# A change to a kernel

A Trainium2 kernel in raw Bass. Each change is traced through the code before it is run; then its result is given, and at the end why.

## The inputs

From the reference program:

~~~python
kernel_name = 'mk_conv_preact_d2_conv_nchw512_1294a0'
~~~

The reference program's inputs, by name, type and shape:

~~~text
x: float32 [2, 512, 64, 64]
L0_conv_ln_w: float32 [512]
L0_conv_ln_b: float32 [512]
L0_conv_in_proj_w: float32 [2048, 512]
L0_conv_conv_w: float32 [1024, 4]
L0_conv_conv_b: float32 [1024]
L0_conv_x_proj_w: float32 [64, 1024]
L0_conv_dt_proj_w: float32 [1024, 32]
L0_conv_dt_proj_b: float32 [1024]
L0_conv_A_log: float32 [1024, 16]
L0_conv_D_skip: float32 [1024]
L0_conv_out_proj_w: float32 [512, 1024]
L1_conv_m: float32 [1024, 512]
~~~

## The kernel

This version passes the check below. Parts that the changes do not touch are left out, as marked.

~~~python
from contextlib import ExitStack
import concourse.bass as bass
from concourse import mybir
F32 = mybir.dt.float32
F32R = mybir.dt.float32r
U32 = mybir.dt.uint32
ALU = mybir.AluOpType
ACT = mybir.ActivationFunctionType
AXX = mybir.AxisListType.X
P = 128
NB = 2
L = 64 * 64
T = 512
NJ = L // T
NG = NB * NJ
# ... lines 16 to 18 left out
KD = DI // P
NS = 16
# ... lines 21 to 30 left out
DELTA, DU, U, Z = range(4)
# ... lines 32 to 34 left out
    def sb(self, name, shape, dt=F32):
        return self.ctx.enter_context(self.nc.sbuf_tensor(f"{self.tag}_{name}", shape, dt))
    def ps(self, name, shape, dt=F32):
        return self.ctx.enter_context(self.nc.psum_tensor(f"{self.tag}_{name}", shape, dt))
    def sem(self, name):
        return self.ctx.enter_context(self.nc.semaphore(f"{self.tag}_{name}"))
# ... lines 41 to 44 left out
def group_params(nc, tag, keep, stats, scale, shift, early=()):
# ... lines 46 to 53 left out
        ps = w.ps("ps", [P, 2, T])
# ... lines 55 to 91 left out
def setup(nc, keep, d):
    with ExitStack() as ctx:
# ... lines 94 to 139 left out
        def _(pe):
            pe.wait_ge(norm_w, 32)
            pe.wait_ge(weights, 16)
            for m in range(2 * KD):
                for k in range(KC):
                    last = nc.tensor.matmul(bias_ps[:, m:m + 1], wf[:, k, m * P:(m + 1) * P], lnb[:, k:k + 1],
# ... lines 146 to 148 left out
        def _(dve):
# ... lines 150 to 157 left out
            with dve.Fori(0, NB * KC // 4) as i:
                for s in range(4):
                    dve.wait_ge(x_tile[s], 16 * i + 16)
                    for j in range(NJ):
                        last = nc.vector.bn_stats(keep.stats[:, 4 * i + s, j, :], xt[:, s, j * T:(j + 1) * T])
# ... lines 163 to 169 left out
def front(nc, keep, d):
    RING = 4
    ORDER = [("x", 0)] + [("d", m) for m in range(4)] + [("z", 0), ("x", 1), ("z", 1), ("x", 2), ("z", 2)]
    ORDER += [("d", m) for m in range(4, KD)] + [(what, m) for m in range(3, KD) for what in "xz"]
    AT = {what: i for i, what in enumerate(ORDER)}
# ... lines 175 to 178 left out
    with ExitStack() as ctx:
# ... lines 180 to 188 left out
        delta = w.sb("delta", [P, KD, T])
        du = w.sb("du", [P, KD, T])
# ... lines 191 to 193 left out
        half = w.sb("half", [P, 2, T])
# ... lines 195 to 320 left out
        def _(act):
# ... lines 322 to 361 left out
            def exp(g, h):
                rows = slice(4 * h, 4 * h + 4)
                act.wait_ge(s_ab, KD * g + KD + 4 * h + 4)
                nc.scalar.activation(e[:, rows, :], e[:, rows, :], ACT.Exp, scale=-1.0).then_inc(s_e, 1)
            def log(g, h):
                rows = slice(4 * h, 4 * h + 4)
# ... lines 368 to 409 left out
            act.sem_inc(s_out, KD)
            act.sem_inc(s_u, 2)
            act.sem_inc(s_z, 4)
            act.sem_inc(s_dt, 1)
            act.sem_inc(s_ab, KD)
# ... lines 415 to 425 left out
        def _(pe):
            def mean(g):
                pe.wait_ge(s_pre, 2 * g + 1)
                pe.wait_ge(s_rs, g + 1)
                nc.tensor.matmul(st_ps[:], keep.mean_w[:], half[:, 0, :], start=True, stop=True).then_inc(s_mu, 1)
            def var(g):
                pe.wait_ge(s_pre, 2 * g + 2)
                nc.tensor.matmul(st_ps[:], keep.mean_w[:], half[:, 0, :], start=True, stop=True).then_inc(s_var, 1)
            def bank_free(g, kind, m, lacks=()):
                at = AT[kind, m] - RING
# ... lines 436 to 439 left out
                past, n = ORDER[at]
# ... lines 441 to 448 left out
            def project(g, kind, m, first=False):
                col = (m if kind == "x" else KD + m) * P
                bank_free(g, kind, m, NO_DT if first else ())
                for k in range(KC):
                    if (kind, m) == ("x", 0):
                        pe.wait_ge(s_xh, KC * g + k + 1)
                        pe.wait_ge(s_xl, KC * g + k + 1)
                    last = split_matmul(nc, mm[:, AT[kind, m] % RING, :], [part[:, k, col:col + P] for part in keep.w_in],
                                        [part[:, k, :] for part in xn], k == 0, k == KC - 1)
                last.then_inc(s_mm, 5 if first and (kind, m) in (("z", 0), ("z", 2)) else 1)
# ... lines 459 to 465 left out
            def project_x(g):
                pe.wait_ge(s_dt, g + 1)
                for m in range(KD):
                    pe.wait_ge(s_u, KD * g + m + 1 + 2)
                    last = nc.tensor.matmul(xd_ps[:], keep.w_xp[:, m, :], u[:, m, :], start=(m == 0), stop=(m == KD - 1))
                last.then_inc(s_xd, 1)
            def main(b, j, after, first):
# ... lines 473 to 479 left out
                project(g, "z", 0, first)
                project(g, "x", 1, first)
                project(g, "z", 1, first)
                project(g, "x", 2, first)
                if after(1):
                    mean(g + 1)
                project(g, "z", 2, first)
                if not first:
                    project_dt(g - 1, 4, KD)
                for m in range(3, KD):
                    project(g, "x", m, first)
                    project(g, "z", m, first)
                    if m == 4 and after(1):
                        var(g + 1)
            pe.sem_inc(s_var, 1)
# ... lines 495 to 502 left out
        def _(dve):
# ... lines 504 to 509 left out
            dve.sem_inc(s_rs, 1)
            dve.sem_inc(s_rl, KD)
            dve.sem_inc(s_cv, 4)
            def over_blocks(t):
                return t[:].rearrange("p (k t) -> p k t", k=1).broadcast_to([P, KC, T])
            def add_blocks(t, n):
                nc.vector.tensor_tensor(half[:], t[:, 0:2, :], t[:, 2:4, :], ALU.add).then_inc(s_half, 1)
                dve.wait_ge(s_half, n + 1)
                nc.vector.tensor_tensor(half[:, 0, :], half[:, 0, :], half[:, 1, :], ALU.add).then_inc(s_pre, 1)
            def norm_v(b, g):
                dve.wait_ge(s_x, 16 * g + 16)
                for k in range(KC):
                    c = b * KC + k
                    nc.vector.tensor_scalar(v[:, k, :], v[:, k, :], keep.scale[:, c:c + 1], keep.shift[:, c:c + 1],
                                            ALU.mult, ALU.add).then_inc(s_v, 1)
# ... lines 525 to 537 left out
            def normalise(g):
                dve.wait_ge(s_rs, g + 2)
                nc.vector.tensor_tensor(v[:], v[:], over_blocks(rs), ALU.mult).then_inc(s_xn, 1)
            def split(g, before=None):
                dve.wait_ge(s_xn, g + 1)
                if before is not None:
                    dve.wait_ge(s_mm, count(before, "z", KD - 1))
# ... lines 545 to 550 left out
            def conv(g, m):
# ... lines 552 to 556 left out
                nc.vector.tensor_scalar(acc[:, m % 2, :], xr[:, slot, 0:T], keep.conv_w[:, m, 0:1],
                                        keep.conv_b[:, m:m + 1], ALU.mult, ALU.add).then_inc(s_cs, 1)
                for i in range(1, TAPS):
                    dve.wait_ge(s_cs, 3 * n + i)
                    last = nc.vector.scalar_tensor_tensor(acc[:, m % 2, :], xr[:, slot, i:i + T], keep.conv_w[:, m, i:i + 1],
                                                          acc[:, m % 2, :], ALU.mult, ALU.add)
                    last.then_inc(s_cs if i < TAPS - 1 else s_cv, 1)
            def positive(g, m):
# ... lines 565 to 568 left out
                nc.vector.tensor_scalar(delta[:, m, :], mm[:, AT["d", m] % RING, :], 0.0, None, ALU.max).then_inc(s_rl, 1)
            def rounded(g, h):
                dve.wait_ge(s_e, 2 * g + h + 1)
                dve.wait_ge(s_c1, KD * g + 4 * h + 4)
                nc.vector.tensor_scalar(r[:], e[:, 4 * h:4 * h + 4, :], 1.0, -1.0, ALU.add, ALU.add).then_inc(s_r, 1)
            def main(b, j, after, first):
                g = b * NJ + j
# ... lines 576 to 598 left out
                    invert(g + 1)
                conv(g, 5)
                if after(1):
                    normalise(g + 1)
                conv(g, 6)
                conv(g, 7)
                if after(1):
                    split(g + 1, g)
            norm_v(0, 0)
            add_values(0)
            centre(0)
            add_squares(0)
            invert(0)
            normalise(0)
            split(0)
            chunks(dve, main)
            for m in range(KD):
                positive(NG - 1, m)
            rounded(NG - 1, 0)
            rounded(NG - 1, 1)
def scan(nc, keep, d):
# ... lines 620 to 663 stand in the diff
        s_dut = w.sem("dut_kept")
        s_bt = w.sem("b_turned")
# ... lines 666 to 698 stand in the diff
            for b in range(NB):
                if before:
                    before(b)
                body(b, 0, 0, [(b - 1, NJ - 1), (b - 1, NJ - 2)] if b else [], True)
                body(b, 1, 1, [(b, 0), (b - 1, NJ - 1)] if b else [(b, 0)], True)
                with eng.Fori(1, NJ // 2 - (b == NB - 1)) as jj:
                    for u in range(2):
                        j = 2 * jj + u
                        body(b, j, u, [(b, j - 1), (b, j - 2)], True)
                if b == NB - 1:
                    body(b, NJ - 2, 0, [(b, NJ - 3), (b, NJ - 4)], True)
# ... lines 710 to 725 stand in the diff
                    sp.dma_start(c_rep[HALF * c:HALF * c + HALF, 2 * q:2 * q + 2],
                                 rows[c].broadcast_to([HALF, 2, T])).then_inc(s_c[q], 16)
# ... lines 728 to 738 stand in the diff
                sp.dma_start(x_res[:, m % 2, :], x_view[b, j][:, m, :]).then_inc(s_x[m % 2], 16)
            def x1_out(g, m):
                sp.wait_ge(s_res, KC * g + m + 1)
                sp.dma_start(d.x1[g][:, m, :], x_res[:, m % 2, :]).then_inc(st_x1[m % 2], 16)
            def body(b, j, u, past, more):
# ... lines 744 to 767 stand in the diff
                        x_in(*past[0], 1)
                    if i in (3, 5) and past:
                        x1_out(g - 1, (i - 3) // 2)
                        x_in(*past[0], (i + 1) // 2)
# ... lines 772 to 792 stand in the diff
            x1_out(NG - 1, 0)
            x_in(NB - 1, NJ - 1, 2)
            x1_out(NG - 1, 1)
            x_in(NB - 1, NJ - 1, 3)
            x1_out(NG - 1, 2)
            x1_out(NG - 1, 3)
            for s in st_x1:
# ... lines 800 to 1075 stand in the diff
                nc.vector.bn_stats(keep.stats[:, b * KC + m, j, :], x_res[:, m % 2, :]).then_inc(s_res, 1)
            def body(b, j, u, past, more):
                g = b * NJ + j
# ... lines 1079 to 1098 stand in the diff
            for m in range(KC):
                statistics(NB - 1, NJ - 1, m)
            dve.wait_ge(s_res, KC * NG)
def memory_setup(nc, keep, d):
    with ExitStack() as ctx:
        w = Place(nc, ctx, "ms")
        mn = w.sb("mn", [P, KK, DIM])
        sq = w.sb("sq", [P, DIM])
        norm = w.sb("norm", [P, KK])
        tr = w.ps("tr", [P, 4, T])
        s_sq = w.sem("squares")
        s_root = w.sem("root")
        step = w.sem("step")
        s_mn = w.sem("scaled")
        s_tr = w.sem("transposed")
        s_hi = w.sem("high")
        s_lo = w.sem("low")
        block = ctx.enter_context(nc.Block())
        HALVES = [(c, f) for c in range(KC) for f in range(KM // T)]
        PER = T // P
        @block.scalar
        def _(act):
# ... lines 1121 to 1127 left out
            for n, (c, f) in enumerate(HALVES):
                act.wait_ge(s_tr, n + 1)
                nc.scalar.activation(keep.mt[0][:, c, f * T:(f + 1) * T], tr[:, n % 4, :], ACT.Copy).then_inc(s_hi, 1)
        @block.tensor
        def _(pe):
            pe.sem_inc(s_lo, 4)
            pe.wait_ge(s_mn, KK)
            for n, (c, f) in enumerate(HALVES):
                pe.wait_ge(s_lo, n + 1)
                for i in range(PER):
                    last = nc.tensor.transpose(tr[:, n % 4, i * P:(i + 1) * P], mn[:, f * PER + i, c * P:(c + 1) * P],
                                               keep.ident[:])
                last.then_inc(s_tr, 1)
        @block.vector
        def _(dve):
# ... lines 1143 to 1147 left out
            for k in range(KK):
                nc.vector.tensor_scalar(mn[:, k, :], keep.m[:, k, :], norm[:, k:k + 1], None, ALU.mult).then_inc(s_mn, 1)
            for n, (c, f) in enumerate(HALVES):
                cols = slice(f * T, (f + 1) * T)
# ... lines 1152 to 1156 left out
def assign(nc, keep, d):
    SUMS = (0, 2, 4, 6, KK)
    TT = T // P
    with ExitStack() as ctx:
# ... lines 1161 to 1177 left out
        sc_ps = w.ps("sc_ps", [P, 2, KM])
        tr_ps = w.ps("tr_ps", [P, 2, T])
        sum_ps = w.ps("sum_ps", [P, 2, T])
# ... lines 1181 to 1209 left out
        def chunks(eng, main):
            def pair(b, i, fixed):
                for u in range(2):
                    g = b * NJ + 2 * i + u
                    if fixed:
                        main(g, u, g // 2, lambda n: (g + n) // NJ if g + n < NG else None, g == 0)
                    else:
                        main(g, u, b * (NJ // 2) + i, lambda n: b, False)
            for b in range(NB):
# ... lines 1219 to 1221 left out
                with eng.Fori(head, NJ // 2 - 1) as i:
                    pair(b, i, False)
                pair(b, NJ // 2 - 1, True)
        @block.sync
        def _(sp):
# ... lines 1227 to 1238 left out
            for u in range(2):
                sp.sem_inc(st_e[u], 16)
# ... lines 1241 to 1245 left out
        def _(pool):
            nc.gpsimd.memset(keep.count[:], 0.0).then_inc(s_zc, 1)
            pool.wait_ge(s_zc, 1)
            def main(g, u, i, after, first):
                for s in range(TT):
# ... lines 1251 to 1253 left out
                    nc.gpsimd.tensor_tensor(keep.count[:], keep.count[:], oh[:, u, s, :].bitcast(F32),
                                            ALU.add).then_inc(s_ct, 1)
            pool.sem_inc(s_ct, TT + 1)
# ... lines 1257 to 1259 left out
        def _(act):
            def norm_v(b, g):
                act.wait_ge(s_x, 16 * g + 16)
                for k in range(KC):
                    c = b * KC + k
                    last = nc.scalar.activation(v[:, k, :], v[:, k, :], ACT.Identity,
                                                bias=keep.shift[:, c:c + 1], scale=keep.scale[:, c:c + 1])
                last.then_inc(s_v, 1)
            def split(g):
                act.wait_ge(s_v, g + 1)
                act.wait_ge(s_sc, TT * g + 1)
                nc.scalar.activation(vp[0][:], v[:], ACT.Copy).then_inc(s_vh, 1)
            def tokens(g, u, s):
# ... lines 1273 to 1275 left out
                nc.scalar.activation(xt[0][:, u, s, :], tr_ps[:, s % 2, :], ACT.Copy).then_inc(s_xh, 1)
                act.wait_ge(s_ss, TT * g + s + 1)
                nc.scalar.activation(sq[:], tr_ps[:, s % 2, :], ACT.Square, accum_out=ss[:, s:s + 1]).then_inc(s_ss, 1)
            def exp(g, s):
# ... lines 1280 to 1282 left out
                nc.scalar.activation(e[:, s % 2, :], sc_ps[:, s % 2, :], ACT.Exp, bias=nb[:, s:s + 1],
                                     scale=rn[:, s:s + 1], accum_out=es[:, s:s + 1]).then_inc(s_ex, 1)
            def turned(g, u, i, s):
                if s == 0:
                    act.wait_ge(st_e[u], 16 * i + 16)
                for f in range(2):
                    act.wait_ge(s_tt, 2 * TT * g + 2 * s + f + 1 + 2 * TT)
                    nc.scalar.activation(et[:, u, 4 * f:4 * f + 4, s * P:(s + 1) * P],
                                         tr_ps[:, f, :].rearrange("p (k t) -> p k t", t=P), ACT.Copy).then_inc(s_et, 1)
# ... lines 1292 to 1315 left out
        def _(pe):
            def turn_tokens(g, s):
# ... lines 1318 to 1321 left out
                for k in range(KC):
                    last = nc.tensor.transpose(tr_ps[:, s % 2, k * P:(k + 1) * P], v[:, k, s * P:(s + 1) * P],
                                               keep.ident[:])
                last.then_inc(s_vt, 1)
            def turn_exp(g, s, tokens_before=None):
                pe.wait_ge(s_en, TT * g + s + 1)
                for f in range(2):
# ... lines 1329 to 1331 left out
                    for i in range(4):
                        k = 4 * f + i
                        last = nc.tensor.transpose(tr_ps[:, f, i * P:(i + 1) * P], e[:, s % 2, k * P:(k + 1) * P],
                                                   keep.ident[:])
                    last.then_inc(s_tt, 1)
            def sums(g, u, k):
# ... lines 1338 to 1340 left out
                for s in range(TT):
                    for part in xt:
                        last = nc.tensor.matmul(sum_ps[:, k % 2, :], oh[:, u, s, k * P:(k + 1) * P], part[:, u, s, :],
                                                start=(s == 0 and part is xt[0]), stop=(s == TT - 1 and part is xt[1]))
                last.then_inc(s_sp, 1)
            def main(g, u, i, after, first):
# ... lines 1347 to 1351 left out
                for s in range(TT):
# ... lines 1353 to 1355 left out
                    for f in range(KM // T):
                        cols = slice(f * T, (f + 1) * T)
                        for k in range(KC):
                            last = split_matmul(nc, sc_ps[:, s % 2, cols], [t[:, k, s * P:(s + 1) * P] for t in vp],
# ... lines 1360 to 1381 left out
        def _(dve):
# ... lines 1383 to 1425 left out
            def add(g, k):
# ... lines 1427 to 1446 left out
def readout(nc, keep, d):
    with ExitStack() as ctx:
# ... lines 1449 to 1455 left out
        o_ps = w.ps("o_ps", [P, 2, KC, T])
# ... lines 1457 to 1468 left out
        s_st = [w.sem(f"out_stored{i}") for i in range(2)]
# ... lines 1470 to 1506 left out
        def _(pe):
            pe.sem_inc(s_o, 2 * KC)
            pe.wait_ge(s_one, 1)
            for k in range(KK):
                last = nc.tensor.matmul(o_ps[:, 0, 0, k:k + 1], keep.count[:, k * P:(k + 1) * P], ones[:],
# ... lines 1512 to 1514 left out
            def body(g, u, i):
                pe.wait_ge(s_eh, g + 1)
                pe.wait_ge(s_el, g + 3)
                for m in range(KC):
                    pe.wait_ge(s_r, KC * g + m + 1)
                    for k in range(KK):
                        last = split_matmul(nc, o_ps[:, u, m, :], [t[:, k, m * P:(m + 1) * P] for t in nm],
# ... lines 1522 to 1562 left out
def program(nc, d):
    d.spill = nc.dram_tensor("spill", (NG, P, KD, 4, T), F32).ap()
    d.bc = nc.dram_tensor("bc", (NG, 2 * NS, T), F32).ap()
    d.x1 = nc.dram_tensor("x1", (NG, P, KC, T), F32).ap()
    d.soft = nc.dram_tensor("soft", (NG, P, KK, T), F32).ap()
    keep = Names()
    with ExitStack() as all_phases:
        w = Place(nc, all_phases, "keep")
        keep.ident = w.sb("ident", [P, P])
        keep.gavg = w.sb("gavg", [P, P])
        keep.gn_eps = w.sb("gn_eps", [P, 1])
        keep.stats = w.sb("stats", [P, NB * KC, NJ, 6])
        keep.scale = w.sb("scale", [P, NB * KC])
        keep.shift = w.sb("shift", [P, NB * KC])
# ... lines 1577 to 1579 left out
            keep.dskip = w.sb("dskip", [P, KD])
# ... lines 1581 to 1583 left out
                keep.b_in = w.sb("b_in", [P, 2 * KD])
# ... lines 1585 to 1621 left out
    rows = lambda t: t.reshape(-1, P, *t.shape[1:]).swapaxes(0, 1)
# ... lines 1623 to 1655 left out
~~~

## The check

Each version is built for the chip and then run in the instruction-level simulator with its race detector on. The run must end, and the outputs must be finite and agree with the reference within bounds. A version can fail by a data race, a semaphore race, a deadlock, NaN or inf, wrong values, a read of memory that it has not written, or a refusal by the build. The simulator fills memory that was never written with NaN and refuses most reads of bytes that still belong to an earlier tile.

## Change 1, to the kernel above

~~~diff
--- before.py
+++ after.py
@@ -620,44 +620,38 @@
     HALF = P // 2
     PAIRS = 8
     SCANS = 2 * PAIRS
+    ALL = KD * PAIRS
     BLOCKS = NG * KD
-    BY_PE = (0, 2)
-    BY_POOL = (1, 3)
-    FILLED = (0, 1, 4, 5)
-    IN_PLACE = (3, 7)
-    POOLED = (0, 1, 2, 4, 5, 6)
-    SLOT = (0, 1, 2, 0, 1, 2, 1, 2)
-    TURNED = 0
-    NDIAG = 4 * len(BY_PE) * 4
+    SLOT = [n % 3 for n in range(ALL - 1)] + [1]
+    PAST = [ALL - 4 - ALL, ALL - 1 - ALL, ALL - 2 - ALL] + [n - 3 for n in range(3, ALL - 1)] + [ALL - 3]
+    NDIAG = 4 * NS
+    AHEAD = 3
     with ExitStack() as ctx:
         w = Place(nc, ctx, "sc")
-        b_rep = w.sb("b_rep", [P, len(BY_POOL), 2, T])
         c_rep = w.sb("c_rep", [P, NS // 2, T])
         b_row = w.sb("b_row", [NS, T])
         b_col = w.sb("b_col", [P, 4, NS])
-        diag = w.sb("diag", [P, 2, 4 * len(BY_PE), 4, HALF])
+        diag = w.sb("diag", [P, 2, NS, 4, HALF])
         fold = w.sb("fold", [P, HALF])
-        dd = w.sb("dd", [P, 2, 2, 2, T])
-        uz = w.sb("uz", [P, 2, 2, T])
+        delta = w.sb("delta", [P, 2, 2, T])
+        duz = w.sb("duz", [P, 4, 3, T])
         dut = w.sb("dut", [P, 2, 4, P])
-        da = w.sb("da", [P, len(FILLED), 2, T])
-        dbu = w.sb("dbu", [P, len(BY_POOL), 2, 2, T])
+        da = w.sb("da", [P, 4, 2, T])
         hc = w.sb("hc", [P, PAIRS, 2, T])
         state = w.sb("state", [P, KD, SCANS])
         yg = w.sb("yg", [P, 2, KD, T])
         w_out = w.sb("w_out", [P, KD, DIM])
-        skip = w.sb("skip", [P, KD, P])
+        skip = w.sb("skip", [P, KD, HALF])
         x_res = w.sb("x_res", [P, 2, T])
-        ring = w.ps("ring", [P, 3, 2, T])
+        ring = w.ps("ring", [P, 3, 2 * T])
         y_ps = w.ps("y_ps", [P, T])
         o_ps = w.ps("o_ps", [P, T])
         s_w = w.sem("w_out_loaded")
         s_skip = w.sem("skip_made")
-        s_b = [w.sem(f"b_loaded{q}") for q in range(len(BY_POOL))]
         s_c = [w.sem(f"c_loaded{q}") for q in range(4)]
         s_row = w.sem("b_row_loaded")
-        s_dd = [w.sem(f"delta_loaded{i}") for i in range(2)]
-        s_uz = [w.sem(f"u_z_loaded{i}") for i in range(2)]
+        s_delta = [w.sem(f"delta_loaded{i}") for i in range(2)]
+        s_duz = [w.sem(f"du_u_z_loaded{i}") for i in range(4)]
         s_x = [w.sem(f"x_loaded{i}") for i in range(2)]
         s_zero = w.sem("state_zeroed")
         s_turn = w.sem("du_turned")
@@ -666,33 +660,23 @@
         s_col = w.sem("b_col_kept")
         s_diag = w.sem("diag_made")
         s_da = w.sem("da_done")
-        s_fill = w.sem("dbu_by_pe")
-        s_dbu = w.sem("dbu_by_pool")
+        s_fill = w.sem("dbu_done")
         s_h = w.sem("h_done")
         s_st = w.sem("state_kept")
-        s_hd = w.sem("weighed_by_dve")
-        s_hp = w.sem("weighed_by_pool")
+        s_hp = w.sem("weighed")
         s_acc = w.sem("hc_summed")
         s_yg = w.sem("gated")
-        s_free = w.sem("slot_found_free")
+        s_free = w.sem("waits_passed")
         s_op = w.sem("projected")
         s_sum = w.sem("x1_summed")
         s_res = w.sem("x1_done")
         st_x1 = [w.sem(f"x1_stored{i}") for i in range(2)]
         block = ctx.enter_context(nc.Block())
         x_view = d.x.rearrange("b (k p) (j r) w -> b j p k (r w)", p=P, j=NJ)
-        def h_count(g, i, p):
-            return SCANS * (KD * g + i) + 2 * p + 2
-        def st_count(g, i, p):
-            return PAIRS * (KD * g + i) + p + 1
-        def acc_count(g, i, q):
+        def pairs(g, i, p):
+            return ALL * g + PAIRS * i + p + 1
+        def summed(g, i, q):
             return 4 * (KD * g + i) + q + 1
-        def hd_count(g, i, p):
-            return len(IN_PLACE) * (KD * g + i) + IN_PLACE.index(p) + 1
-        def hp_count(g, i, p):
-            return len(POOLED) * (KD * g + i) + POOLED.index(p) + 1
-        def loaded(g, i, dmas):
-            return 16 * dmas * (KD // 2 * g + i // 2 + 1)
         def begun(value):
             return not isinstance(value, int) or value > 0
         def chunks(eng, body, before=None):
@@ -710,16 +694,12 @@
                     body(b, NJ - 1, 1, [(b, NJ - 2), (b, NJ - 3)], False)
         @block.sync
         def _(sp):
-            def dd_in(g, i):
-                src = d.spill[g][:, i, DELTA:U, :].rearrange("(h p) x t -> p h x t", h=2)
+            def delta_in(g, i):
+                src = d.spill[g][:, i, DELTA, :].rearrange("(h p) t -> p h t", h=2)
                 for c in range(2):
-                    sp.dma_start(dd[HALF * c:HALF * c + HALF, i % 2], src).then_inc(s_dd[i % 2], 16)
-            def uz_in(g, i):
-                sp.dma_start(uz[:, i % 2], d.spill[g][:, i, U:, :]).then_inc(s_uz[i % 2], 16)
-            def b_in(g, k):
-                rows = d.bc[g][4 * BY_POOL[k]:4 * BY_POOL[k] + 4, :].rearrange("(r c a) t -> c a r t", c=2, a=1)
-                for c in range(2):
-                    sp.dma_start(b_rep[HALF * c:HALF * c + HALF, k], rows[c].broadcast_to([HALF, 2, T])).then_inc(s_b[k], 16)
+                    sp.dma_start(delta[HALF * c:HALF * c + HALF, i % 2], src).then_inc(s_delta[i % 2], 16)
+            def duz_in(g, i):
+                sp.dma_start(duz[:, i % 4], d.spill[g][:, i, DU:, :]).then_inc(s_duz[i % 4], 16)
             def c_in(g, q):
                 rows = d.bc[g][NS + 4 * q:NS + 4 * q + 4, :].rearrange("(r c a) t -> c a r t", c=2, a=1)
                 for c in range(2):
@@ -728,11 +708,8 @@
             def row_in(g):
                 sp.dma_start(b_row[:], d.bc[g][0:NS, :]).then_inc(s_row, 16)
             def c_next(g, q):
-                sp.wait_ge(s_acc, acc_count(g, KD - 1, q))
+                sp.wait_ge(s_acc, summed(g, KD - 1, q))
                 c_in(g + 1, q)
-            def b_next(g, k):
-                sp.wait_ge(s_dbu, 2 * (KD * g + KD - 1) + k + 1)
-                b_in(g + 1, k)
             def x_in(b, j, m):
                 g = b * NJ + j
                 sp.wait_ge(st_x1[m % 2], 32 * g + 16 * (m // 2) + 16)
@@ -744,24 +721,24 @@
                 g = b * NJ + j
                 for i in range(KD):
                     n = KD * g + i
-                    ahead = (g, i + 1) if i + 1 < KD else (g + 1, 0)
-                    follows = i + 1 < KD or more
-                    if i == KD - 1 and more:
-                        b_next(g, 0)
-                    if follows:
+                    if i + 1 < KD:
                         if begun(n):
                             sp.wait_ge(s_h, SCANS * n)
-                        dd_in(*ahead)
+                        delta_in(g, i + 1)
                     if i == 0 and past:
-                        c_next(g - 1, 2)
                         c_next(g - 1, 3)
-                    if i == 0 and more:
-                        sp.wait_ge(s_bt, g + 1)
-                        row_in(g + 1)
-                    if follows:
-                        if begun(n):
-                            sp.wait_ge(s_yg, n)
-                        uz_in(*ahead)
+                    if i == 1 and not (isinstance(g, int) and g + 2 >= NG):
+                        sp.wait_ge(s_bt, g + 2)
+                        row_in(g + 2)
+                    if i + 2 < KD or more:
+                        ahead = (g, i + 2) if i + 2 < KD else (g + 1, i + 2 - KD)
+                        if begun(n - 1):
+                            sp.wait_ge(s_yg, n - 1)
+                        if i + 1 == KD:
+                            sp.wait_ge(s_h, SCANS * n)
+                        duz_in(*ahead)
+                        if i + 1 == KD:
+                            delta_in(g + 1, 0)
                     if i == 1 and past:
                         if len(past) > 1:
                             x1_out(g - 2, 3)
@@ -772,21 +749,22 @@
                     if i == 7:
                         if past:
                             x1_out(g - 1, 2)
+                        x_in(b, j, 0)
                         if more:
-                            b_next(g, 1)
                             c_next(g, 0)
                             c_next(g, 1)
-                        x_in(b, j, 0)
+                            c_next(g, 2)
             for s in st_x1:
                 sp.sem_inc(s, 16)
             row_in(0)
-            dd_in(0, 0)
-            uz_in(0, 0)
-            for k in range(len(BY_POOL)):
-                b_in(0, k)
+            duz_in(0, 0)
+            delta_in(0, 0)
+            duz_in(0, 1)
             for q in range(4):
                 c_in(0, q)
             sp.dma_start(w_out[:], d.w_out).then_inc(s_w, 16)
+            sp.wait_ge(s_bt, 1)
+            row_in(1)
             chunks(sp, body)
             x1_out(NG - 2, 3)
             x_in(NB - 1, NJ - 1, 1)
@@ -800,276 +778,217 @@
                 sp.wait_ge(s, 32 * NG + 16)
         @block.gpsimd
         def _(pool):
-            def decay_input(g, i, k):
-                p = 2 * BY_POOL[k] + 1
-                pool.wait_ge(s_dd[i % 2], loaded(g, i, 2))
-                if i == 0:
-                    pool.wait_ge(s_b[k], 32 * g + 32)
-                before = h_count(g, i, p) - SCANS
-                if begun(before):
-                    pool.wait_ge(s_h, before)
-                for h in range(2):
-                    du = dd[:, i % 2, h, 1:2, :].broadcast_to([P, 2, T])
-                    done = nc.gpsimd.tensor_tensor(dbu[:, k, h], b_rep[:, k], du, ALU.mult)
-                done.then_inc(s_dbu, 1)
-            def weigh(g, i, p):
-                q = p // 2
-                if i == 0:
-                    pool.wait_ge(s_c[q], 32 * g + 32)
-                pool.wait_ge(s_st, st_count(g, i, p))
-                nc.gpsimd.tensor_tensor(hc[:, p], hc[:, p], c_rep[:, 2 * q:2 * q + 2, :], ALU.mult).then_inc(s_hp, 1)
             def body(b, j, u, past, more):
                 g = b * NJ + j
                 for i in range(KD):
-                    decay_input(g, i, 1)
-                    weigh(g, i, 0)
-                    weigh(g, i, 1)
-                    if i + 1 < KD:
-                        decay_input(g, i + 1, 0)
-                    elif more:
-                        decay_input(g + 1, 0, 0)
-                    weigh(g, i, 2)
-                    weigh(g, i, 4)
-                    weigh(g, i, 5)
-                    weigh(g, i, 6)
-            decay_input(0, 0, 0)
+                    for p in range(PAIRS):
+                        q = p // 2
+                        if i == 0 and p % 2 == 0:
+                            pool.wait_ge(s_c[q], 32 * g + 32)
+                        pool.wait_ge(s_st, pairs(g, i, p))
+                        nc.gpsimd.tensor_tensor(hc[:, p], hc[:, p], c_rep[:, 2 * q:2 * q + 2, :], ALU.mult).then_inc(s_hp, 1)
             chunks(pool, body)
         @block.scalar
         def _(act):
             def keep_state(g, i, p):
-                if p in IN_PLACE:
-                    act.wait_ge(s_hd, hd_count(g, i, p))
-                    src = ring[:, SLOT[p], :, T - 1]
-                else:
-                    act.wait_ge(s_h, h_count(g, i, p))
-                    src = hc[:, p, :, T - 1]
-                nc.scalar.activation(state[:, i, 2 * p:2 * p + 2], src, ACT.Copy).then_inc(s_st, 1)
+                act.wait_ge(s_h, 2 * pairs(g, i, p))
+                nc.scalar.activation(state[:, i, 2 * p:2 * p + 2], hc[:, p, :, T - 1], ACT.Copy).then_inc(s_st, 1)
             def keep_turned(g, i):
                 act.wait_ge(s_turn, KD * g + i + 1)
-                nc.scalar.activation(dut[:, i % 2].rearrange("p k d -> p (k d)"), ring[:, TURNED, 0, :], ACT.Copy).then_inc(s_dut, 1)
+                nc.scalar.activation(dut[:, i % 2].rearrange("p k d -> p (k d)"), y_ps[:], ACT.Copy).then_inc(s_dut, 1)
             def keep_column(g):
                 act.wait_ge(s_bt, g + 1)
                 if begun(g):
                     act.wait_ge(s_diag, NDIAG * g)
-                nc.scalar.activation(b_col[:].rearrange("p k n -> p (k n)"), ring[:, TURNED, 1, 0:4 * NS], ACT.Copy).then_inc(s_col, 1)
+                nc.scalar.activation(b_col[:].rearrange("p k n -> p (k n)"), y_ps[:, 0:4 * NS], ACT.Copy).then_inc(s_col, 1)
             def make_diag(g, u, e):
-                at, k = divmod(e, 4)
-                q, n = divmod(at, 4)
-                n += 4 * BY_PE[q]
+                n, k = divmod(e, 4)
                 if e == 0:
                     act.wait_ge(s_col, g + 1)
-                nc.scalar.activation(diag[:, u, at, k, :], fold[:], ACT.Copy, scale=b_col[:, k, n:n + 1]).then_inc(s_diag, 1)
+                nc.scalar.activation(diag[:, u, n, k, :], fold[:], ACT.Copy, scale=b_col[:, k, n:n + 1]).then_inc(s_diag, 1)
             def x1_sum(g, m):
                 act.wait_ge(s_op, KC * g + m + 1)
                 nc.scalar.activation(x_res[:, m % 2, :], o_ps[:], ACT.Copy).then_inc(s_sum, 1)
-            def decay(g, i, p):
+            def decays(g, i, p):
                 if p == 0:
-                    act.wait_ge(s_dd[i % 2], loaded(g, i, 2))
-                if p == 2:
-                    before = st_count(g, i, 7) - PAIRS
-                    if begun(before):
-                        act.wait_ge(s_st, before)
-                if p == 3:
-                    act.wait_ge(s_h, h_count(g, i, 0))
-                if p == 6:
-                    act.wait_ge(s_h, h_count(g, i, 4))
-                if p == 7:
-                    act.wait_ge(s_h, h_count(g, i, 5))
+                    act.wait_ge(s_delta[i % 2], 32 * (KD // 2 * g + i // 2 + 1))
                 for r in range(2):
                     c = SCANS * i + 2 * p + r
-                    to = da[:, FILLED.index(p), r, :] if p in FILLED else ring[:, SLOT[p], r, :]
-                    nc.scalar.activation(to, dd[:, i % 2, p % 2, 0, :], ACT.Exp,
+                    nc.scalar.activation(da[:, p % 4, r, :], delta[:, i % 2, p % 2, :], ACT.Exp,
                                          scale=keep.neg_a[:, c:c + 1]).then_inc(s_da, 1)
             def body(b, j, u, past, more):
                 g = b * NJ + j
+                made = 0
                 for i in range(KD):
                     for p in range(PAIRS):
-                        if p >= 3:
-                            keep_state(g, i, p - 3)
+                        if p == 5:
+                            if i + 1 < KD:
+                                keep_turned(g, i + 1)
+                            elif more:
+                                keep_turned(g + 1, 0)
+                            if i == 0 and more:
+                                keep_column(g + 1)
+                        if p >= AHEAD:
+                            keep_state(g, i, p - AHEAD)
                         elif i:
-                            keep_state(g, i - 1, p + 5)
+                            keep_state(g, i - 1, p + PAIRS - AHEAD)
                         elif past:
-                            keep_state(g - 1, KD - 1, p + 5)
-                        decay(g, i, p)
-                        if p == 5 and i in (2, 4, 6) and past:
+                            keep_state(g - 1, KD - 1, p + PAIRS - AHEAD)
+                        decays(g, i, p)
+                        if p == 6 and i in (2, 4, 6) and past:
                             x1_sum(g - 1, i // 2 - 1)
-                        if p == 5 and i == 0 and len(past) > 1:
+                        if p == 6 and i == 0 and len(past) > 1:
                             x1_sum(g - 2, KC - 1)
-                        if p == 6 and i == 0 and more:
-                            keep_column(g + 1)
-                        if p == 6 and i + 1 < KD:
-                            keep_turned(g, i + 1)
-                        elif p == 6 and more:
-                            keep_turned(g + 1, 0)
-                        if i and 1 <= p <= 5 and 5 * (i - 1) + p - 1 < NDIAG and more:
-                            make_diag(g + 1, 1 - u, 5 * (i - 1) + p - 1)
+                        if i and more:
+                            for e in range(made, NDIAG if (i, p) == (KD - 1, PAIRS - 1) else made + 1 + (p == 0)):
+                                make_diag(g + 1, 1 - u, e)
+                                made = e + 1
             act.sem_inc(s_sum, 1)
+            keep_turned(0, 0)
             keep_column(0)
-            keep_turned(0, 0)
             act.wait_ge(s_skip, KD + 1)
             for e in range(NDIAG):
                 make_diag(0, 0, e)
             chunks(act, body)
-            for p in range(5, 8):
+            for p in range(PAIRS - AHEAD, PAIRS):
                 keep_state(NG - 1, KD - 1, p)
             x1_sum(NG - 2, 3)
             for m in range(KC):
                 x1_sum(NG - 1, m)
         @block.tensor
         def _(pe):
-            def turn(g, i, free=None):
-                pe.wait_ge(s_dd[i % 2], loaded(g, i, 2))
-                if free:
-                    pe.wait_ge(s_st, st_count(*free, 3))
-                pe.sem_inc(s_free, 1)
+            def turn(g, i):
+                pe.wait_ge(s_duz[i % 4], 16 * (KD // 4 * g + i // 4 + 1))
+                before = KD * g + i - 1
+                if begun(before):
+                    pe.wait_ge(s_yg, before)
                 for k in range(4):
-                    for h in range(2):
-                        src = dd[0:HALF, i % 2, h, 1, k::4]
-                        done = nc.tensor.transpose(ring[:, TURNED, 0, k * P + HALF * h:k * P + HALF * h + HALF], src,
-                                                   keep.ident[0:HALF, 0:HALF])
+                    done = nc.tensor.transpose(y_ps[:, k * P:k * P + P], duz[:, i % 4, 0, k::4], keep.ident[:])
                 done.then_inc(s_turn, 1)
             def turn_b(g):
                 pe.wait_ge(s_row, 16 * g + 16)
+                pe.wait_ge(s_dut, KD * g - KD + 2 if begun(g) else 1)
                 pe.sem_inc(s_free, 1)
                 for k in range(4):
-                    done = nc.tensor.transpose(ring[:, TURNED, 1, NS * k:NS * k + NS], b_row[:, k::4], keep.ident[0:NS, 0:NS])
+                    done = nc.tensor.transpose(y_ps[:, NS * k:NS * k + NS], b_row[:, k::4], keep.ident[0:NS, 0:NS])
                 done.then_inc(s_bt, 1)
             def fill(g, u, i, p):
                 q, h = divmod(p, 2)
+                at = PAIRS * i + p
+                free = 2 * (ALL * g + PAST[at] + 1)
+                if begun(free):
+                    pe.wait_ge(s_h, free)
                 if p == 0:
                     pe.wait_ge(s_dut, KD * g + i + 1)
-                    if i == 0:
-                        pe.wait_ge(s_diag, NDIAG * g + NDIAG)
-                    if i == 1:
-                        pe.wait_ge(s_col, g + 1)
-                if p == 1:
-                    before = h_count(g, i, 6) - SCANS
-                    if begun(before):
-                        pe.wait_ge(s_h, before)
-                if p == 4:
-                    pe.wait_ge(s_h, h_count(g, i, 1))
-                if p == 5:
-                    pe.wait_ge(s_h, h_count(g, i, 2))
+                if i == 0 and h == 0:
+                    pe.wait_ge(s_diag, NDIAG * g + 16 * q + 16)
                 pe.sem_inc(s_free, 1)
-                at = 4 * BY_PE.index(q)
                 for k in range(4):
                     for c in range(2):
                         for r in range(2):
                             rows = slice(HALF * r, HALF * r + HALF)
-                            to = ring[HALF * c:HALF * c + HALF, SLOT[p], r, :].rearrange("p (t n) -> p n t", n=2)
-                            done = nc.tensor.matmul(to[:, :, k::4],
-                                                    dut[rows, i % 2, k, HALF * h:HALF * h + HALF],
-                                                    diag[rows, u, at + c:at + 4:2, k, :], start=True, stop=True)
+                            to = ring[HALF * c:HALF * c + HALF, SLOT[at], T * r:T * r + T].rearrange("p (t n) -> p n t", n=2)
+                            done = nc.tensor.matmul(to[:, :, k::4], dut[rows, i % 2, k, HALF * h:HALF * h + HALF],
+                                                    diag[rows, u, 4 * q + c:4 * q + 4:2, k, :], start=True, stop=True)
                 done.then_inc(s_fill, 1)
             def add_up(g, i, q):
-                for p in (2 * q, 2 * q + 1):
-                    if p in IN_PLACE:
-                        pe.wait_ge(s_hd, hd_count(g, i, p))
-                    else:
-                        pe.wait_ge(s_hp, hp_count(g, i, p))
+                pe.wait_ge(s_hp, pairs(g, i, 2 * q + 1))
                 for r in range(2):
                     for h in range(2):
                         done = nc.tensor.matmul(y_ps[HALF * h:HALF * h + HALF, :], fold[:], hc[:, 2 * q + h, r, :],
                                                 start=False, stop=(q == 3 and r == 1))
                 done.then_inc(s_acc, 1)
-            def add_skip(g, i):
-                pe.wait_ge(s_uz[i % 2], loaded(g, i, 1))
-                before = KD * g + i
-                if begun(before):
-                    pe.wait_ge(s_yg, before)
-                nc.tensor.matmul(y_ps[:], skip[:, i, :], uz[:, i % 2, 0, :], start=True, stop=False)
+            def add_skip(g, i, turned, column):
+                if turned:
+                    pe.wait_ge(s_dut, KD * g + i + 2)
+                else:
+                    pe.wait_ge(s_yg, KD * g + i)
+                if column:
+                    pe.wait_ge(s_col, g + 2)
+                pe.sem_inc(s_free, 1)
+                for h in range(2):
+                    rows = slice(HALF * h, HALF * h + HALF)
+                    nc.tensor.matmul(y_ps[rows, :], skip[rows, i, :], duz[rows, i % 4, 1, :], start=True, stop=False)
             def project(g, u, m, first, last):
                 for i in range(first, last):
                     if i == 0:
                         pe.wait_ge(s_sum, KC * g + m + 1)
-                    done = nc.tensor.matmul(o_ps[:], w_out[:, i, m * P:(m + 1) * P], yg[:, u, i, :],
-                                            start=(i == 0), stop=False)
+                    nc.tensor.matmul(o_ps[:], w_out[:, i, m * P:(m + 1) * P], yg[:, u, i, :], start=(i == 0), stop=False)
                 if last == KD:
                     pe.wait_ge(s_x[m % 2], 32 * g + 16 * (m // 2) + 16)
-                    nc.tensor.matmul(o_ps[:], keep.ident[:], x_res[:, m % 2, :], start=False, stop=True).then_inc(s_op, 1)
+                    pe.sem_inc(s_free, 1)
+                    for h in range(2):
+                        rows = slice(HALF * h, HALF * h + HALF)
+                        done = nc.tensor.matmul(o_ps[rows, :], fold[rows, :], x_res[rows, m % 2, :], start=False, stop=True)
+                    done.then_inc(s_op, 1)
             def body(b, j, u, past, more):
                 g = b * NJ + j
                 for i in range(KD):
-                    if i or past:
-                        last = (g, i - 1) if i else (g - 1, KD - 1)
-                        add_up(*last, 2)
-                        add_up(*last, 3)
-                    ahead = (g, u, i + 1) if i + 1 < KD else (g + 1, 1 - u, 0)
                     follows = i + 1 < KD or more
+                    nxt = (g, u, i + 1) if i + 1 < KD else (g + 1, 1 - u, 0)
+                    half = 4 * (i % 2)
+                    fill(g, u, i, 3)
+                    if i:
+                        add_up(g, i - 1, 3)
+                    elif past:
+                        add_up(g - 1, KD - 1, 3)
                     fill(g, u, i, 4)
+                    if past:
+                        project(g - 1, 1 - u, i // 2, half, half + 2)
+                    if follows:
+                        turn(nxt[0], nxt[2])
                     fill(g, u, i, 5)
+                    if i == 0 and more:
+                        turn_b(g + 1)
+                    add_skip(g, i, follows, i == 0 and more)
+                    add_up(g, i, 0)
+                    fill(g, u, i, 6)
+                    add_up(g, i, 1)
+                    fill(g, u, i, 7)
                     if past:
-                        project(g - 1, 1 - u, i // 2, 4 * (i % 2), 4 * (i % 2) + 2)
-                    add_skip(g, i)
+                        project(g - 1, 1 - u, i // 2, half + 2, half + 4)
                     if follows:
-                        turn(ahead[0], ahead[2], (g, i))
-                        if i == 0 and more:
-                            turn_b(g + 1)
-                    add_up(g, i, 0)
+                        fill(*nxt, 0)
+                        fill(*nxt, 1)
+                    add_up(g, i, 2)
                     if follows:
-                        fill(*ahead, 0)
-                    if past:
-                        project(g - 1, 1 - u, i // 2, 4 * (i % 2) + 2, 4 * (i % 2) + 4)
-                    if follows:
-                        fill(*ahead, 1)
-                    add_up(g, i, 1)
+                        fill(*nxt, 2)
             turn(0, 0)
+            pe.wait_ge(s_skip, KD + 1)
             turn_b(0)
-            pe.wait_ge(s_skip, KD + 1)
             pe.wait_ge(s_w, 16)
             pe.wait_ge(s_col, 1)
-            fill(0, 0, 0, 0)
-            fill(0, 0, 0, 1)
+            for p in range(3):
+                fill(0, 0, 0, p)
             chunks(pe, body)
-            add_up(NG - 1, KD - 1, 2)
             add_up(NG - 1, KD - 1, 3)
             pe.wait_ge(s_yg, BLOCKS)
             for m in range(KC):
                 project(NG - 1, 1, m, 0, KD)
         @block.vector
         def _(dve):
+            nc.vector.tensor_tensor(fold[:], keep.ident[:, 0:HALF], keep.ident[:, HALF:P], ALU.add).then_inc(s_skip, 1)
+            dve.wait_ge(s_skip, 1)
             for i in range(KD):
-                nc.vector.tensor_scalar(skip[:, i, :], keep.ident[:], keep.dskip[:, i:i + 1], None,
-                                        ALU.mult).then_inc(s_skip, 1)
-            nc.vector.tensor_tensor(fold[:], keep.ident[:, 0:HALF], keep.ident[:, HALF:P], ALU.add).then_inc(s_skip, 1)
+                nc.vector.tensor_scalar(skip[:, i, :], fold[:], keep.dskip[:, i:i + 1], None, ALU.mult).then_inc(s_skip, 1)
             def before(b):
                 if b:
-                    dve.wait_ge(s_st, b * NJ * KD * PAIRS)
+                    dve.wait_ge(s_st, b * NJ * ALL)
                 nc.vector.memset(state[:], 0.0).then_inc(s_zero, 1)
                 dve.wait_ge(s_zero, b + 1)
             def recur(g, i, p, r):
-                q, h = divmod(p, 2)
-                n = KD * g + i
-                s = SLOT[p]
-                if r == 0 and p in FILLED:
-                    dve.wait_ge(s_fill, len(FILLED) * n + FILLED.index(p) + 1)
-                if r == 0 and p not in FILLED:
-                    dve.wait_ge(s_dbu, 2 * n + BY_POOL.index(q) + 1)
-                dve.wait_ge(s_da, SCANS * n + 2 * p + r + 1)
-                if r == 0 and p not in IN_PLACE:
-                    free = acc_count(g, i, q) - 4
-                    if begun(free):
-                        dve.wait_ge(s_acc, free)
-                to = ring[:, s, r, :] if p in IN_PLACE else hc[:, p, r, :]
-                if p in FILLED:
-                    decay = da[:, FILLED.index(p), r, :]
-                    added = ring[:, s].rearrange("p b t -> p (b t)")[:, r::2]
-                else:
-                    decay, added = ring[:, s, r, :], dbu[:, BY_POOL.index(q), h, r, :]
-                nc.vector.tensor_tensor_scan(to, decay, added, state[:, i, 2 * p + r:2 * p + r + 1],
-                                             ALU.mult, ALU.add).then_inc(s_h, 1)
-            def weigh(g, i, p):
-                q = p // 2
-                if i == 0:
-                    dve.wait_ge(s_c[q], 32 * g + 32)
-                free = acc_count(g, i, q) - 4
-                if begun(free):
+                at = PAIRS * i + p
+                if r == 0:
+                    dve.wait_ge(s_fill, pairs(g, i, p))
+                dve.wait_ge(s_da, 2 * pairs(g, i, p) + r - 1)
+                free = summed(g, i, p // 2) - 4
+                if p % 2 == 0 and r == 0 and begun(free):
                     dve.wait_ge(s_acc, free)
-                dve.wait_ge(s_h, h_count(g, i, p))
-                nc.vector.tensor_tensor(hc[:, p], ring[:, SLOT[p]], c_rep[:, 2 * q:2 * q + 2, :], ALU.mult).then_inc(s_hd, 1)
+                nc.vector.tensor_tensor_scan(hc[:, p, r, :], da[:, p % 4, r, :], ring[:, SLOT[at], r::2],
+                                             state[:, i, 2 * p + r:2 * p + r + 1], ALU.mult, ALU.add).then_inc(s_h, 1)
             def gate(g, u, i):
-                dve.wait_ge(s_acc, acc_count(g, i, 3))
-                nc.vector.tensor_tensor(yg[:, u, i, :], y_ps[:], uz[:, i % 2, 1, :], ALU.mult).then_inc(s_yg, 1)
+                dve.wait_ge(s_acc, summed(g, i, 3))
+                nc.vector.tensor_tensor(yg[:, u, i, :], y_ps[:], duz[:, i % 4, 2, :], ALU.mult).then_inc(s_yg, 1)
             def statistics(b, j, m):
                 g = b * NJ + j
                 dve.wait_ge(s_sum, KC * g + m + 1 + 1)
@@ -1079,20 +998,15 @@
                 for i in range(KD):
                     for p in range(PAIRS):
                         recur(g, i, p, 0)
-                        if p == 4:
-                            weigh(g, i, 3)
-                        if p == 0 and i:
-                            weigh(g, i - 1, 7)
-                        if p == 3 and i:
+                        if p == 2 and i:
                             gate(g, u, i - 1)
-                        elif p == 3 and past:
+                        elif p == 2 and past:
                             gate(g - 1, 1 - u, KD - 1)
                         recur(g, i, p, 1)
-                        if p == 6 and i in (2, 4, 6) and past:
+                        if p == 7 and i in (2, 4, 6) and past:
                             statistics(*past[0], i // 2 - 1)
-                        if p == 6 and i == 0 and len(past) > 1:
+                        if p == 7 and i == 0 and len(past) > 1:
                             statistics(*past[1], KC - 1)
-                weigh(g, KD - 1, 7)
             chunks(dve, body, before)
             gate(NG - 1, 1, KD - 1)
             statistics(NB - 1, NJ - 2, KC - 1)
~~~

### Trace

1. The hunks, in order.
   - Constants: `BY_PE`, `BY_POOL`, `FILLED`, `IN_PLACE`, `POOLED`, `TURNED` go. `SLOT` and `PAST` become 64-entry lists, `NDIAG` is 64, `AHEAD` is 3.
   - Buffers: `b_rep`, `dd`, `uz`, `dbu` go. `delta`, `duz` come, `diag` grows, `skip` halves, `ring` is `[P, 3, 2*T]`.
   - Semaphores: `s_b`, `s_dd`, `s_uz`, `s_dbu`, `s_hd` go; `s_delta`, `s_duz` come. The count helpers become `pairs` and `summed`.
   - Sync: new loads `delta_in`, `duz_in`; `row_in` runs one chunk earlier.
   - Pool: only weighs `hc`, all eight pairs.
   - Scalar: state, turned `du`, column, diagonals, decays. `keep_turned` moves to `p == 5`, `x1_sum` to `p == 6`.
   - Tensor: all pairs filled by matmul; `turn` and `turn_b` write `y_ps`; `add_skip` and the residual use half-row matmuls; the order in `body` is new.
   - Vector: every scan reads `da` and `ring` and writes `hc`; the gate moves to `p == 2`.

2. Space. Old changed SBUF bytes per partition: 8192 + 16384 + 8192 + 16384 + 16384 + 16384 + 4096 = 86016. New: `delta` 8192, `duz` 24576, `da` 16384, `diag` 32768, `skip` 2048 = 83968. The total shrinks. PSUM holds 6 + 1 + 1 = 8 banks, exactly the eight there are.

3. Do ring slots collide? `SLOT` is n % 3 up to 62, then 1 for 63. `PAST[0]` names 60 of the previous chunk (slot 0), `PAST[1]` names 63 (slot 1), `PAST[2]` names 62 (slot 2), and `PAST[63]` is 61 (slot 1). Each names the last user of its slot, and `pe.wait_ge(s_h, free)` with `free = 2 * (ALL * g + PAST[at] + 1)` waits for both its scans. Closed by that line.

4. Are the fill values laid out right? `turn` puts time 4m+k on row m of `dut`. Rows of half r carry times 256r + 4m' + k, and the output goes to bank r at element 2(4m'+k)+n. The scan reads `ring[:, SLOT[at], r::2]`, element 2·time + r, which matches. The two row tiles of a fill write different banks. The scan has one PSUM tensor input and one SBUF input, which is legal for VectorE.

5. Is `da` overwritten early? `decays` of pair p reuses the slot of pair p-4. Just before it, `keep_state` of pair p-3 waits `s_h` for 2*pairs of p-3, past both scans of p-4. In the first block p = 0..2 have no such wait, and four slots cover them.

6. Loads. `duz_in` for block n+2 reuses the slot of n-2 and waits `s_yg` >= n-1, so gate n-2 is done. At i = 7, `delta_in(g + 1, 0)` follows a wait for 16n scans, so block n-1, the slot's last user, is finished. Each slot's semaphore has one generation in flight.

7. Is `y_ps` safe while shared? `turn` of block n+1 waits `s_yg` >= n, so gate n-1 has read the bank. `turn_b(g+1)` waits `s_dut` >= 8g+2, the copy of turned block (g, 1). `add_skip` waits `s_dut` 8g+i+2, and `s_col` g+2 if the column was turned too. Each write follows the previous read.

8. `add_skip` uses row tile 0 into partitions 0-63 and row tile 64 into 64-127 of one bank. The Trainium skill's PSUM page quotes the vendor against different row tiles in one bank at once, while its measured collision is per bank and quadrant; these quadrants differ. A possible complaint, not a certain one. With `start=True`, each half clears only its own quadrants, so the following `add_up` accumulates properly.

9. Scalar against Tensor order. The first chunk, g = 0, has empty `past`, so `project` and `x1_sum` are not called. Scalar at block i, p = 5 runs `keep_turned(0, i + 1)`, waiting `s_turn` >= i+2. Tensor reaches `turn` after `fill(..., 4)`, which needs scans of pair 1, and after gate n-1, which needs pair 2's first scan. Scalar issued decays 0..4 before p = 5, so these are supplied. Chunk 0 runs.

10. Chunk g = 1, `past` = [(0, 0)]. At i = 0, `project(0, 0, 0, 0, 2)` waits `s_sum` >= 4*0 + 0 + 1 = 1, met by `act.sem_inc(s_sum, 1)`. KC is 4, as the indices `x1_sum(NG - 2, 3)` and `KC - 1` agree. At i = 1 the call covers 4..8 of m = 0 and contains no `i == 0` trip, so no `s_sum` wait.

11. Chunk g = 1, i = 2. Does Tensor get past the projection? The order is `fill(g, u, i, 4)`, then `project(g - 1, 1 - u, i // 2, half, half + 2)`, then `turn(nxt[0], nxt[2])`. The call is `project(0, 0, 1, 0, 2)`; its first trip has `pe.wait_ge(s_sum, KC * g + m + 1)` = 0 + 1 + 1 = 2. `s_sum` is 1. The only later source is `x1_sum(g - 1, i // 2 - 1)`, here `x1_sum(0, 0)`, guarded by `if p == 6 and i in (2, 4, 6) and past`.

12. What does Scalar do before that p = 6? At p = 5 of the same block it calls `keep_turned(1, 3)`, whose first line is `act.wait_ge(s_turn, KD * g + i + 1)` = 8 + 3 + 1 = 12. Turns issued so far: (0,0)..(0,7), then (1,0), (1,1), (1,2), which is 11. The twelfth is `turn(1, 3)`, behind the `project` that waits for `s_sum` 2. Tensor waits for Scalar's p = 6, and Scalar at p = 5 waits for Tensor.

13. Can anything else break the circle? `s_turn` is incremented only in `turn`; `s_sum` only in `x1_sum` and by the single initial increment. Each engine's waits stand in its own program order, and no branch lets either pass. In the removed code `x1_sum` stood at `p == 5` and `keep_turned` at `p == 6`, so `x1_sum` came first; the new positions reverse the two. The data for `x1_sum(0, 0)` is ready: `project(0, 0, 0, 4..8)` at i = 1 needs `s_x` 16, and Sync issues `x_in(b, j, 0)` at i = 7 of chunk 0. So only the order on Scalar is at fault.

14. The remaining places. Chunk g = 2 would meet the same shape at i = 0, where `x1_sum(g - 2, KC - 1)` at p = 6 follows `keep_turned(g, 1)`. Pool's waits on `s_st` and Sync's on `s_acc` add no alternative path. `hc` reuse is held by `summed(g, i, p // 2) - 4`.

15. Weighing. The half-row tiles in one bank (step 8) are only a possible complaint, with disjoint quadrants. The circle of steps 11 and 12 is certain on every schedule, in the second chunk at block 2, once chunk 0 has run. The forecast is a hang: Tensor stuck on `s_sum` >= 2 and Scalar on `s_turn` >= 12.

Verdict before the run: it deadlocks (chance of passing: 3 in 100).

### Result

The version deadlocked.

~~~text
DeadlockException: Deadlock detected!
simulate(): machine quiescent with 37 timeline(s) still parked — deadlock:
  core 0 I-15056: parked on SemWait { wait: SyncWait { sync_type: semaphore, id: 190, ant_name: Some("sc_x1_summed"), wait_mode: sem_ge_imm, wait_value: Some(2), wait_reg: None }, receive_overhead_ns: 29 }
  core 0 I-29627: parked on SemWait { wait: SyncWait { sync_type: semaphore, id: 182, ant_name: Some("sc_dbu_done"), wait_mode: sem_ge_imm, wait_value: Some(86), wait_reg: None }, receive_overhead_ns: 11 }
  core 0 I-5000: parked on SemWait { wait: SyncWait { sync_type: semaphore, id: 183, ant_name: Some("sc_h_done"), wait_mode: sem_ge_imm, wait_value: Some(176), wait_reg: None }, receive_overhead_ns: 0 }
  core 0 I-6638: parked on SemWait { wait: SyncWait { sync_type: semaphore, id: 184, ant_name: Some("sc_state_kept"), wait_mode: sem_ge_imm, wait_value: Some(83), wait_reg: None }, receive_overhead_ns: 35 }
[cut]
~~~

## Trying a fix

Steps 11 and 12 found it: `sc_x1_summed` parked at 2 is Tensor's wait in `project(0, 0, 1, 0, 2)`. The message is cut before `s_turn` 12. A repair must put both `x1_sum` calls before `keep_turned`, including step 14's; `p == 4` does so.

~~~diff
--- before.py
+++ after.py
@@ -836,7 +836,7 @@
                             keep_state(g - 1, KD - 1, p + PAIRS - AHEAD)
                         decays(g, i, p)
-                        if p == 6 and i in (2, 4, 6) and past:
+                        if p == 4 and i in (2, 4, 6) and past:
                             x1_sum(g - 1, i // 2 - 1)
-                        if p == 6 and i == 0 and len(past) > 1:
+                        if p == 4 and i == 0 and len(past) > 1:
                             x1_sum(g - 2, KC - 1)
                         if i and more:
~~~

At `p == 4`, `x1_sum` waits only for `s_op` of a projection that Tensor issues in the preceding block, so it needs nothing from the later `keep_turned`. Its increment then lets Tensor reach `turn`. Counts, buffers and the order of increments on `s_sum` stay the same. The remaining risk is a fault that the hang hid, such as a race in later chunks. Chance of passing: 84 in 100.

The patched version passed the check.

The run confirms that no deadlock, race or wrong value remains in the simulator; the patched version was not run on a chip. The patch cures the cycle and keeps the change whole. It gives up having the copy stand after the turned `du` on Scalar. "A repair must put both" is too strong: Tensor could instead issue `turn`, and at block 0 `turn_b` too, before `project`. The run tested both edits together, so neither is proven alone.

## Why change 1 failed

The deciding rule comes from the code: each engine meets its waits in its own program order, so an increment that stands behind a blocked wait never comes. The removed code was protected because `x1_sum` stood ahead of `keep_turned` on Scalar, so Tensor's projection was released before Scalar asked for the next turn. The cycle involves no timing, so a chip would hang too; not run.

The trace in hindsight. The forecast was right. Steps 11 and 12 decided it, and both hold on recount. The result settles that the first meeting is in chunk 1, block 2. Step 14's second meeting, `x1_sum(0, 3)` behind `keep_turned(2, 1)`, also holds: Tensor would want `s_sum` 5 with 4 reached. The failing run never got there, and the patched version moves that call as well. Step 8's doubt, two row tiles writing different quadrants of one bank, is also in the patched version, where the checker accepts it. That settles nothing for the chip, and the vendor's warning stays open beside the measured per-quadrant collision.

To carry over. When a change reorders a wait and an increment on one engine, and another engine waits for that increment before it supplies what the first one awaits, walk both engines through every block in which a guarded call first runs. Here those are the first chunk with a non-empty `past` and the first with two entries in it. Check that at least one of the two awaited increments stands ahead of its own engine's wait. In the removed code `turn` already stood behind `project`, and `x1_sum` ahead of `keep_turned` was enough.
